# A change to a kernel

A Trainium2 kernel in Tile. Each change is traced through the code before it is run; then its result is given, and at the end why.

## The inputs

The reference program's inputs, by name, type and shape:

~~~text
x: float32 [2, 512, 1024]
ctx_4096: float32 [2, 1024, 1024]
L0_attn_Wq: float32 [1024, 1024]
L0_attn_Wk: float32 [1024, 256]
L0_attn_Wv: float32 [1024, 256]
L0_attn_Wo: float32 [1024, 1024]
L0_xattn_x1_scale: float32 [1]
L0_xattn_x1_zp: float32 [1]
L0_xattn_x2_scale: float32 [1]
L0_xattn_x2_zp: float32 [1]
L0_ffn_weight: float32 [1024, 1024]
L0_ffn_bias: float32 [1024]
~~~

## The kernel

This version passes the check below.

~~~python
from contextlib import ExitStack
import math
import concourse.bass as bass
import concourse.tile as tile
from concourse import mybir
from concourse.masks import make_identity
from concourse._compat import with_exitstack
F32 = mybir.dt.float32
F16 = mybir.dt.float16
BF16 = mybir.dt.bfloat16
I32 = mybir.dt.int32
I16 = mybir.dt.int16
U8 = mybir.dt.uint8
AF = mybir.ActivationFunctionType
ALU = mybir.AluOpType
AX = mybir.AxisListType
PSUM = bass.MemoryType.PSUM
ET = mybir.EngineType
ORDERED = {ET.PE, ET.Activation, ET.DVE, ET.Pool}
B, T, D = 2, 512, 1024
T_ = T
LEAD = 5
ZERO, LN0, LN1, LNP, LNQ = 51.0, 2.5, 18.0, 3.3, 3.4
V0T = (22, 24, 26, 28)
XT = (-9, -8, -7, -6)
V1T = (39, 43, 47, 50)
WD = 1.05
ZB = 36
MB = -12
LNH = (1, 0)
NS = 12
AW, R0, RA, RH, RL = 8.0, 8.9, 11.6, 12.8, 13.9
TB, TC = 19.0, 35.0
SPL, TRN, ROW = 11.3, 12.2, 12.5
PVT = (9.6, 10.8, 12.2, 13.0)
ADD = ((1, 13.0), (2, 15.9), (3, 18.0))
SUM = 21.3
FIN = (22.0, 22.7, 25.0, 26.0, 28.0, 28.9, 30.0)
NT = T // 128
KT = D // 128
NH, NKV, HD = 32, 8, 32
GS = NH // NKV
EPS = 1e-5
NEG = -3.0e38
@with_exitstack
def layer_kernel(
    ctx: ExitStack,
    tc: tile.TileContext,
    x: bass.AP,
    cx: bass.AP,
    wq: bass.AP,
    wk: bass.AP,
    wv: bass.AP,
    wo: bass.AP,
    s1: bass.AP,
    z1: bass.AP,
    s2: bass.AP,
    z2: bass.AP,
    fwt: bass.AP,
    fb: bass.AP,
    cosd: bass.AP,
    sind: bass.AP,
    out: bass.AP,
):
    nc = tc.nc
    V, A, G, PE = nc.vector, nc.scalar, nc.gpsimd, nc.tensor
    A.preload_act_table_set("natural_log_exp_and_others")
    cnt = [0]
    def mk(pool, shape, dt, tag, **k):
        cnt[0] += 1
        return pool.tile(list(shape), dt, tag=tag, name=f"{tag}_{cnt[0]}", **k)
    const = ctx.enter_context(tc.tile_pool(name="const", bufs=1))
    small = ctx.enter_context(tc.tile_pool(name="small", bufs=4))
    big = ctx.enter_context(tc.tile_pool(name="big", bufs=1))
    ps_s = ctx.enter_context(tc.tile_pool(name="ps_s", bufs=2, space=PSUM))
    ps_t = ctx.enter_context(tc.tile_pool(name="ps_t", bufs=2, space=PSUM))
    ps_v = ctx.enter_context(tc.tile_pool(name="ps_v", bufs=3, space=PSUM))
    ps_a = ctx.enter_context(tc.tile_pool(name="ps_a", bufs=1, space=PSUM))
    rawp = ctx.enter_context(tc.tile_pool(name="rawp", bufs=4))
    wp = ctx.enter_context(tc.tile_pool(name="wp", bufs=6))
    identf = mk(const, [128, 128], F32, "identf")
    make_identity(nc, identf)
    ident16 = mk(const, [128, 128], F16, "ident16")
    V.tensor_copy(ident16, identf)
    identb = mk(const, [128, 128], BF16, "identb")
    V.tensor_copy(identb, identf)
    ones = mk(const, [128, 128], F32, "ones")
    V.memset(ones, 1.0)
    onesb = mk(const, [128, 128], BF16, "onesb")
    V.memset(onesb, 1.0)
    nmask = mk(const, [128, 128], BF16, "nmask")
    V.memset(nmask, 0.0)
    G.affine_select(nmask, nmask, pattern=[[-1, 128]], compare_op=ALU.is_ge, fill=NEG, base=0, channel_multiplier=1)
    cosb = mk(const, [128, T], F32, "cosb")
    sinb = mk(const, [128, T], F32, "sinb")
    ctxT = [mk(big, [128, 2, KT, T], F16, f"ctx{b}") for b in range(B)]
    def rstd_of(mv, n=128):
        v = mk(small, [128, 1], F32, "rs_v")
        V.tensor_scalar(v, mv[:, 1:2], EPS, None, ALU.add)
        ln = mk(small, [128, 1], F32, "rs_ln")
        A.activation(ln, v, AF.Ln)
        y = mk(small, [128, 1], F32, "rs_y")
        A.activation(y, ln, AF.Exp, scale=-0.5)
        t = mk(small, [128, 1], F32, "rs_t")
        V.tensor_tensor(t, y, y, ALU.mult)
        V.scalar_tensor_tensor(t, t, -0.5, v, ALU.mult, ALU.mult)
        r = mk(small, [128, 1], F32, "rs_r")
        V.scalar_tensor_tensor(r, t, 1.5, y, ALU.add, ALU.mult)
        return r
    def stats(xt):
        st = mk(small, [128, 2, 6], F32, "bnst")
        for i in range(2):
            V.bn_stats(st[:, i, :], xt[:, i * 512:(i + 1) * 512])
        mv = mk(small, [128, 2], F32, "bnmv")
        V.bn_aggr(mv, st)
        return mv, rstd_of(mv)
    def wload(src):
        sv = src.rearrange("(k p) n -> p k n", p=128)
        raws = []
        for h in range(2):
            raw = mk(rawp, [128, 4, 256], F32, "raw")
            nc.sync.dma_start(out=raw, in_=sv[:, 4 * h:4 * h + 4, :])
            raws.append(raw)
        return raws
    def wsplit_at(T, src, wf, done, n=128, dt=1.0, eng=None, lo_t=None, lead=5.0):
        st = {}
        kk = 512 // n
        np_ = KT // kk
        def load():
            if n == 256:
                st["raws"] = wload(src())
            else:
                raw = mk(rawp, [128, KT, n], F32, "raw")
                nc.sync.dma_start(out=raw, in_=src().rearrange("(k p) n -> p k n", p=128))
                st["raws"] = [raw]
        def raw_(i):
            m = np_ // len(st["raws"])
            return st["raws"][i // m][:, (i % m) * kk:(i % m + 1) * kk, :]
        def out_(j, i):
            return st["w"][j][:, i * kk:(i + 1) * kk, :]
        def square(i):
            if i == 0:
                st["w"] = wf()
                st["ss"] = mk(small, [128, np_], F32, f"w_ss{np_}", bufs=2)
            A.activation(out_(0, i), raw_(i), AF.Square, accum_out=st["ss"][:, i:i + 1])
        def total():
            st["tot"] = mk(ps_s, [128, 512], F32, "s")
            PE.matmul(st["tot"][:, 0:np_], lhsT=ones, rhs=st["ss"], start=True, stop=True)
        def clamp():
            n2 = st["n2"] = mk(small, [128, 1], F32, "w_n2", bufs=2)
            V.tensor_reduce(n2, st["tot"][:, 0:np_], AX.X, ALU.add)
            V.tensor_scalar(n2, n2, 1e-36, 1e38, ALU.max, ALU.min)
        def root():
            ln = mk(small, [128, 1], F32, "w_ln", bufs=2)
            A.activation(ln, st["n2"], AF.Ln)
            st["p"] = mk(small, [128, 1], F32, "w_p", bufs=2)
            A.activation(st["p"], ln, AF.Exp, scale=-0.5)
        def power():
            cnt[0] += 1
            p2 = st["p2"] = const.tile([128, 1], F32, tag=f"w_p2_{cnt[0]}", name=f"w_p2_{cnt[0]}")
            V.tensor_scalar(p2.bitcast(I32), st["p"].bitcast(I32), 0x7F800000, None, ALU.bitwise_and)
            st["sg"] = mk(small, [128, 1], F32, "w_sg", bufs=2)
            V.tensor_scalar(st["sg"], p2, 16384.0, None, ALU.mult)
            done(p2)
        def high(i):
            if eng is None:
                A.activation(out_(0, i), raw_(i), AF.Copy, scale=st["sg"])
            elif eng is V:
                V.tensor_scalar(out_(0, i), raw_(i), st["sg"], None, ALU.mult)
            else:
                G.tensor_scalar(raw_(i), raw_(i), st["sg"], 1.0, ALU.mult, ALU.mult)
                V.tensor_copy(out_(0, i), raw_(i))
        def low(i):
            if eng is G:
                G.tensor_tensor(out_(1, i), raw_(i), out_(0, i), ALU.subtract)
            else:
                V.scalar_tensor_tensor(out_(1, i), raw_(i), st["sg"], out_(0, i), ALU.mult, ALU.subtract)
        at_(T - lead, load)
        for i in range(np_):
            at_(T + dt * i, lambda i=i: square(i))
        e = T + dt * (np_ - 1)
        at_(e + dt + 0.4, total)
        at_(e + dt + 0.6, clamp)
        at_(e + dt + 0.9, root)
        at_(e + dt + 1.2, power)
        for i in range(np_):
            at_(e + dt + 1.5 + dt * i, lambda i=i: high(i))
            at_(e + dt + 2.1 + dt * i if lo_t is None else lo_t[i], lambda i=i: low(i))
    def mm3(ps, wh, wl, ah, al, kt, nk, wside):
        pairs = ((wh, ah), (wl, ah), (wh, al)) if wside else ((ah, wh), (al, wh), (ah, wl))
        for i, (l, r) in enumerate(pairs):
            PE.matmul(ps, lhsT=l, rhs=r, start=(kt == 0 and i == 0), stop=(kt == nk - 1 and i == 2))
    ev = []
    def at_(t, fn):
        ev.append((t, len(ev), fn))
    def flush(end=None):
        todo = sorted((e for e in ev if end is None or e[0] < end), key=lambda v: v[:2])
        ev[:] = [e for e in ev if end is not None and e[0] >= end]
        for _, _, fn in todo:
            fn()
    woT = []
    so = [None] * 4
    def wo_prep(T, h, c, lo_t=None):
        n = 2 * h + c
        cs = slice(c * 256, (c + 1) * 256)
        def half():
            if len(woT) == h:
                woT.append(mk(xnp, [128, 2, KT, 512], F16, "big16"))
            return woT[h][:, 0, :, cs], woT[h][:, 1, :, cs]
        def done(p):
            s = so[n] = const.tile([128, 1], F32, tag=f"so{n}", name=f"so{n}")
            V.tensor_tensor(s, p, wsc["v"], ALU.mult)
            V.reciprocal(s, s)
            V.tensor_scalar(s, s, 2.0 ** -24, None, ALU.mult)
        wsplit_at(T, lambda: wo[:, n * 256:(n + 1) * 256], half, done, n=256, lo_t=lo_t)
    wsc = {}
    sc = mk(const, [128, 4], F32, "sc")
    inv = mk(const, [128, 2], F32, "inv")
    cc = mk(const, [128, 2], F32, "cc")
    cu = mk(const, [128, 2], U8, "cu")
    rr = mk(const, [128, 2], F32, "rr")
    ncc = mk(const, [128, 2], F32, "ncc")
    s12 = mk(const, [128, 4], F32, "s12")
    def scalars():
        for i, a in enumerate((s1, z1, s2, z2)):
            nc.sync.dma_start(out=sc[:, i:i + 1], in_=a.partition_broadcast(128))
        for i in range(2):
            V.reciprocal(inv[:, i:i + 1], sc[:, 2 * i:2 * i + 1])
            V.tensor_copy(cu[:, i:i + 1], sc[:, 2 * i + 1:2 * i + 2])
            V.tensor_copy(cc[:, i:i + 1], cu[:, i:i + 1])
            V.tensor_tensor(rr[:, i:i + 1], sc[:, 2 * i + 1:2 * i + 2], cc[:, i:i + 1], ALU.subtract)
        V.tensor_scalar(ncc, cc, -1.0, None, ALU.mult)
        V.tensor_tensor(s12[:, 0:1], sc[:, 0:1], sc[:, 2:3], ALU.mult)
        V.scalar_tensor_tensor(s12[:, 1:2], rr[:, 0:1], -1.0, s12[:, 0:1], ALU.mult, ALU.mult)
        V.scalar_tensor_tensor(s12[:, 2:3], rr[:, 1:2], -1.0, s12[:, 0:1], ALU.mult, ALU.mult)
        V.tensor_tensor(s12[:, 3:4], rr[:, 0:1], rr[:, 1:2], ALU.mult)
        V.scalar_tensor_tensor(s12[:, 3:4], s12[:, 3:4], float(D), s12[:, 0:1], ALU.mult, ALU.mult)
    NTI = B * NT
    x2s = {}
    tl_st = [{} for _ in range(NTI)]
    def wo_half(i, h, T=None, pool=None, tag="v", wd=WD):
        b, tt = divmod(i, NT)
        st = tl_st[i]
        cols = slice(tt * 128, (tt + 1) * 128)
        pool = ps_v if pool is None else pool
        def begin():
            if h == 0:
                st["xr"] = mk(rawp, [128, D], F32, "raw")
                nc.sync.dma_start(out=st["xr"], in_=x[b, cols, :])
                if b == 0:
                    st["x1"] = mk(wp, [128, D], F32, "w_hl")
                else:
                    if tt == 0:
                        x2s[b] = mk(big, [128, NT, D], F32, "ctx0")
                    st["x1"] = x2s[b][:, tt, :]
        def mm(k):
            if k == 0:
                st["ps", h] = mk(pool, [128, 512], F32, tag)
            mm3(st["ps", h], woT[h][:, 0, k, :], woT[h][:, 1, k, :], ctxT[b][:, 0, k, cols], ctxT[b][:, 1, k, cols], k, KT, False)
        def evac():
            for j in range(2):
                js = slice(h * 512 + j * 256, h * 512 + (j + 1) * 256)
                V.scalar_tensor_tensor(st["x1"][:, js], st["ps", h][:, j * 256:(j + 1) * 256], so[2 * h + j], st["xr"][:, js], ALU.mult, ALU.add)
        if T is None:
            begin()
            for k in range(KT):
                mm(k)
            evac()
            return
        at_(T - 4, begin)
        for k in range(KT):
            at_(T + wd * k, lambda k=k: mm(k))
        at_(T + wd * KT, evac)
    def t_wo(i):
        b, tt = divmod(i, NT)
        st = tl_st[i]
        if "x1" not in st:
            for h in range(2):
                wo_half(i, h)
        st["rt"] = mk(const, [128, 1], F32, f"rt{i}")
        mv, r = stats(st["x1"])
        a1 = mk(small, [128, 2], F32, "a1")
        V.tensor_tensor(a1[:, 0:1], r, inv[:, 0:1], ALU.mult)
        V.tensor_tensor(a1[:, 1:2], mv[:, 0:1], a1[:, 0:1], ALU.mult)
        V.tensor_tensor(a1[:, 1:2], sc[:, 1:2], a1[:, 1:2], ALU.subtract)
        q1u = mk(t1, [128, D], U8, "q8", bufs=2)
        V.tensor_scalar(q1u, st["x1"], a1[:, 0:1], a1[:, 1:2], ALU.mult, ALU.add)
        q1 = mk(t1, [128, D], BF16, "q16", bufs=2)
        rs = mk(small, [128, 1], F32, "rsum")
        A.activation(q1, q1u, AF.Identity, bias=ncc[:, 0:1], accum_out=rs)
        V.tensor_scalar(st["rt"], rs, s12[:, 2:3], s12[:, 3:4], ALU.mult, ALU.add)
        tp = mk(ps_s, [128, KT, 128], BF16, "s")
        for k in range(KT):
            PE.transpose(tp[:, k, :], q1[:, k * 128:(k + 1) * 128], identb)
        if i % 2 == 0:
            st["q1T2"] = mk(wp, [128, 2, KT, 128], BF16, "w_hl")
        st["q1T"] = tl_st[i - i % 2]["q1T2"][:, i % 2]
        A.activation(st["q1T"], tp, AF.Copy)
    xnp = ctx.enter_context(tc.tile_pool(name="xnp", bufs=2))
    with ExitStack() as at:
        kvp = at.enter_context(tc.tile_pool(name="kvp", bufs=1))
        qsp = at.enter_context(tc.tile_pool(name="qsp", bufs=4))
        rp = at.enter_context(tc.tile_pool(name="rp", bufs=2))
        pp = at.enter_context(tc.tile_pool(name="pp", bufs=2))
        kst = mk(kvp, [98, B, NKV, T], F16, "kst")
        vt = mk(kvp, [128, B, NT, NKV * HD], F32, "vt")
        xn = {}
        xts = {}
        def x_load(j):
            xt = xts[j] = mk(pp, [128, D], F32, "p1", bufs=2) if j % 4 < 2 else mk(qsp, [128, D], F32, "qst")
            b, tt = divmod(j, NT)
            nc.sync.dma_start(out=xt, in_=x[b, tt * 128:(tt + 1) * 128, :])
        def ln_at(T, b, tt):
            j = b * NT + tt
            cols = slice(tt * 128, (tt + 1) * 128)
            st = {}
            def a():
                if tt == 0:
                    xn[b] = mk(xnp, [128, 2, KT, T_], F16, "big16")
                s = mk(small, [128, 2, 6], F32, "bnst")
                for i in range(2):
                    V.bn_stats(s[:, i, :], xts[j][:, i * 512:(i + 1) * 512])
                st["mv"] = mk(small, [128, 2], F32, "bnmv")
                V.bn_aggr(st["mv"], s)
                st["v"] = mk(small, [128, 1], F32, "rs_v")
                V.tensor_scalar(st["v"], st["mv"][:, 1:2], EPS, None, ALU.add)
            def b_():
                ln = mk(small, [128, 1], F32, "rs_ln")
                A.activation(ln, st["v"], AF.Ln)
                st["y"] = mk(small, [128, 1], F32, "rs_y")
                A.activation(st["y"], ln, AF.Exp, scale=-0.5)
            def c():
                y, v = st["y"], st["v"]
                t = mk(small, [128, 1], F32, "rs_t")
                V.tensor_tensor(t, y, y, ALU.mult)
                V.scalar_tensor_tensor(t, t, -0.5, v, ALU.mult, ALU.mult)
                r = mk(small, [128, 1], F32, "rs_r")
                V.scalar_tensor_tensor(r, t, 1.5, y, ALU.add, ALU.mult)
                st["r"] = mk(small, [128, 1], F32, "r10")
                V.tensor_scalar(st["r"], r, 1024.0, None, ALU.mult)
            def d():
                V.tensor_scalar(xts[j], xts[j], st["mv"][:, 0:1], st["r"], ALU.subtract, ALU.mult)
            def e():
                st["hi"] = mk(rp, [128, D], F16, ("ro_n", "ro_y")[tt % 2], bufs=1)
                if LNH[b]:
                    A.copy(st["hi"], xts[j])
                else:
                    V.tensor_copy(st["hi"], xts[j])
            def f():
                st["lo"] = mk(pp, [128, D], F16, ("p2", "p3")[tt % 2], bufs=1)
                G.tensor_tensor(st["lo"], xts[j], st["hi"], ALU.subtract)
            def g(n):
                st["tp", n] = mk(ps_t, [128, KT, 128], F16, "t")
                for k in range(KT):
                    PE.transpose(st["tp", n][:, k, :], st[n][:, k * 128:(k + 1) * 128], ident16)
            def h(n):
                if n == "hi":
                    A.activation(xn[b][:, 0, :, cols], st["tp", n], AF.Copy)
                else:
                    V.tensor_copy(xn[b][:, 1, :, cols], st["tp", n])
            for t, fn in ((0, a), (1.4, b_), (1.6, c), (2.1, d), (2.75, e), (3.3, f), (3.4, lambda: g("hi")), (4.8, lambda: h("hi")), (5.2, lambda: g("lo")), (7.4, lambda: h("lo"))):
                at_(T + t, fn)
        def rope_mul(ps, st, i):
            if i == 0:
                st["u"] = mk(rp, [128, T_], F32, "ro_u")
                st["t"] = mk(rp, [128, T_], F32, "ro_s")
            u, t = st["u"], st["t"]
            if i == 0:
                V.tensor_tensor(t[0:64, :], ps[64:128, :], sinb[64:128, :], ALU.mult)
            elif i == 1:
                V.tensor_tensor(t[64:128, :], ps[0:64, :], sinb[0:64, :], ALU.mult)
            else:
                V.tensor_tensor(u, ps, cosb, ALU.mult)
        def rope_add(st):
            G.tensor_tensor(st["u"], st["u"], st["t"], ALU.add)
        def rope_hi(st):
            st["hl"] = mk(rp, [128, 2, T], F16, "ro_hl")
            A.copy(st["hl"][:, 0, :], st["u"])
        def rope_lo(st):
            V.tensor_tensor(st["hl"][:, 1, :], st["u"], st["hl"][:, 0, :], ALU.subtract)
        def proj_at(T, dt, b, wf, pool, tag, fin, sp=1.0, steps=None):
            st = {}
            def piece(k, i):
                if k == 0 and i == 0:
                    st["ps"] = mk(pool, [128, 512], F32, tag)
                w = wf()
                l = w[0 if i != 1 else 1][:, k, :]
                r = xn[b][:, 0 if i < 2 else 1, k, :]
                PE.matmul(st["ps"], lhsT=l, rhs=r, start=(k == 0 and i == 0), stop=(k == KT - 1 and i == 2))
            def tile_(tt):
                if tt == 0:
                    st["ps"] = mk(pool, [128, 512], F32, tag)
                w = wf()
                ts = slice(tt * 128, (tt + 1) * 128)
                for k in range(KT):
                    mm3(st["ps"][:, ts], w[0][:, k, :], w[1][:, k, :], xn[b][:, 0, k, ts], xn[b][:, 1, k, ts], k, KT, True)
            if steps:
                for tt, t in enumerate(steps):
                    at_(t, lambda tt=tt: tile_(tt))
                T = steps[-1] + 1.1 - dt * KT
            else:
                for k in range(KT):
                    for i in range(3):
                        at_(T + dt * (k + i / 3), lambda k=k, i=i: piece(k, i))
            e = T + dt * KT - AW
            for i in range(3):
                at_(e + R0 + sp * i, lambda i=i: rope_mul(st["ps"], st, i))
            d = 2 * (sp - 1)
            at_(e + d + RA, lambda: rope_add(st))
            at_(e + d + RH, lambda: rope_hi(st))
            at_(e + d + RL, lambda: rope_lo(st))
            at_(e + d + RL + 0.1, lambda: fin(st["hl"]))
        def kproj_at(T, dt, b, c, sp=1.0, steps=None):
            def fin(hl):
                gs = slice(4 * c, 4 * c + 4)
                for j in range(3):
                    nc.sync.dma_start(out=kst[32 * j:32 * j + 32, b, gs, :], in_=hl[:, j // 2, :])
            proj_at(T, dt, b, lambda: W["k", c], ps_v, "v", fin, sp, steps)
        def stage_a(T, dt, u, sp=1.0, steps=None):
            g, b = units[u]
            def fin(hl):
                qst = un[u]["qst"] = mk(qsp, [98, GS, T_], F16, "qst")
                for j in range(3):
                    nc.sync.dma_start(out=qst[32 * j:32 * j + 32, :, :], in_=hl[:, j % 2, :])
            proj_at(T, dt, b, lambda: W[g], ps_a, "a", fin, sp, steps)
        def vproj_at(T, b, tt):
            st = {}
            def mm():
                st["ps"] = mk(ps_v, [128, 512], F32, "v")
                for k in range(KT):
                    cols = slice(tt * 128, (tt + 1) * 128)
                    mm3(st["ps"][:, 0:256], W["v"][0][:, k, :], W["v"][1][:, k, :], xn[b][:, 0, k, cols], xn[b][:, 1, k, cols], k, KT, False)
            at_(T, mm)
            at_(T + 2.2, lambda: A.activation(vt[:, b, tt, :], st["ps"][:, 0:256], AF.Copy, scale=2.0 ** -14))
        def stage_b(T, u, sp=1.0):
            g, b = units[u]
            st = un[u]
            st["nm"] = None
            def tile_(j, qt, n, per, h0):
                if j == 0:
                    st["nm"] = mk(small, [128, GS, NT], F32, "nm")
                ps = st["s", j] = mk(ps_s, [128, 512], F32, "s")
                pv = ps[:, 0:per * n].rearrange("p (h n) -> p h n", n=n)
                for h in range(per):
                    PE.matmul(pv[:, h, :], lhsT=st["qst"][0:96, h0 + h, qt * 128:(qt + 1) * 128], rhs=kst[0:96, b, g, 0:n], start=True, stop=False)
                    PE.matmul(pv[:, h, n - 128:n], lhsT=identb, rhs=nmask, start=False, stop=True)
            def reduce_(j, qt, n, per, h0):
                pv = st["s", j][:, 0:per * n].rearrange("p (h n) -> p h n", n=n)
                V.tensor_reduce(st["nm"][:, h0:h0 + per, qt], pv, AX.X, ALU.max, negate=True)
            def split():
                nm = st["nm"].rearrange("p a b -> p (a b)")
                r = st["r"] = mk(small, [128, 2, GS * NT], F16, "rhl")
                V.tensor_scalar(r[:, 0, :], nm, 2.0 ** -15, None, ALU.mult)
                V.scalar_tensor_tensor(r[:, 1, :], nm, 2.0 ** -15, r[:, 0, :], ALU.mult, ALU.subtract)
            def turn():
                st["tp"] = mk(ps_s, [128, 128], F16, "s")
                PE.transpose(st["tp"][0:32, :], st["r"].rearrange("p a b -> p (a b)"), ident16)
            def rows():
                rt = mk(small, [32, 128], F16, "rt")
                A.copy(rt, st["tp"][0:32, :])
                nc.sync.dma_start(out=st["qst"][96:98, :, :], in_=rt)
            j = 0
            for qt in (3, 2, 1, 0):
                n = 128 * (qt + 1)
                per = 512 // n if qt < 2 else 1
                for h0 in range(0, GS, per):
                    a = (j, qt, n, per, h0)
                    at_(T + sp * j, lambda a=a: tile_(*a))
                    at_(T + sp * j + 0.5, lambda a=a: reduce_(*a))
                    j += 1
            e = T + (sp - 1) * j
            at_(e + SPL, split)
            at_(e + TRN, turn)
            at_(e + ROW, rows)
        def stage_c(T, u):
            g, b = units[u]
            st = un[u]
            def tile_(j, kc, q0, n, per, h0):
                ps = st["t", j] = mk(ps_t, [128, 512], F32, "t")
                sv = ps[:, 0:per * n].rearrange("p (h n) -> p h n", n=n)
                for h in range(per):
                    PE.matmul(sv[:, h, :], lhsT=kst[0:98, b, g, q0:q0 + 128], rhs=st["qst"][0:98, h0 + h, q0:T_], start=True, stop=True)
            def exp_(j, kc, q0, n, per, h0):
                if h0 == 0:
                    st["p", kc] = mk(pp, [128, GS, n], F32, f"p{kc}", bufs=2 if kc < 2 else 1)
                sv = st["t", j][:, 0:per * n].rearrange("p (h n) -> p h n", n=n)
                A.activation(st["p", kc][:, h0:h0 + per, :], sv, AF.Exp, scale=W[g, "c"])
            def select(kc):
                d = st["p", kc][:, :, 0:128]
                G.affine_select(d, d, pattern=[[0, GS], [1, 128]], compare_op=ALU.is_ge, fill=0.0, base=0, channel_multiplier=-1)
            def pv(kc):
                q0 = 128 * kc
                if kc == 0:
                    st["pv"] = mk(ps_v, [128, 512], F32, "v")
                for h in range(GS):
                    PE.matmul(st["pv"][32 * h:32 * h + 32, q0:T_], lhsT=vt[:, b, kc, 32 * g:32 * g + 32], rhs=st["p", kc][:, h, :],
                              start=(kc == 0), stop=(kc == NT - 1), tile_position=(0, 32 * h))
            def add(kc):
                q0 = 128 * kc
                G.tensor_tensor(st["p", 0][:, :, q0:T_], st["p", 0][:, :, q0:T_], st["p", kc], ALU.add)
            def sums():
                st["sp"] = mk(ps_v, [128, 512], F32, "v")
                for h in range(GS):
                    PE.matmul(st["sp"][32 * h:32 * h + 32, :], lhsT=ones[:, 0:32], rhs=st["p", 0][:, h, :], start=True, stop=True, tile_position=(0, 32 * h))
            def inv_a():
                st["cn"] = mk(rp, [128, 512], F32, "ro_n", bufs=1)
                A.activation(st["cn"], st["sp"], AF.Ln)
            def inv_b():
                st["y"] = mk(rp, [128, 512], F32, "ro_y", bufs=1)
                A.activation(st["y"], st["cn"], AF.Exp, scale=-1.0)
            def n1():
                V.tensor_tensor(st["cn"], st["sp"], st["y"], ALU.mult)
            def n2():
                V.scalar_tensor_tensor(st["y"], st["cn"], -2.0, st["y"], ALU.add, ALU.mult)
            def n3():
                V.scalar_tensor_tensor(st["cn"], st["pv"], -1.0, st["y"], ALU.mult, ALU.mult)
            def hi_():
                A.copy(ctxT[b][:, 0, g, :], st["cn"])
            def lo_():
                V.tensor_tensor(ctxT[b][:, 1, g, :], st["cn"], ctxT[b][:, 0, g, :], ALU.subtract)
            j = 0
            for kc in range(NT):
                q0 = 128 * kc
                n = T_ - q0
                per = 512 // n if kc > 1 else 1
                for h0 in range(0, GS, per):
                    a = (j, kc, q0, n, per, h0)
                    at_(T + j + 0.6, lambda a=a: tile_(*a))
                    at_(T + j + 0.9, lambda a=a: exp_(*a))
                    j += 1
            for kc, t in enumerate((4.3, 8.3, 10.3, 11.3)):
                at_(T + t, lambda kc=kc: select(kc))
            for kc, t in enumerate(PVT):
                at_(T + t, lambda kc=kc: pv(kc))
            for kc, t in ADD:
                at_(T + t, lambda kc=kc: add(kc))
            at_(T + SUM, sums)
            for d, fn in zip(FIN, (inv_a, inv_b, n1, n2, n3, hi_, lo_)):
                at_(T + d, fn)
        units = [(g, 0) for g in range(LEAD)]
        for g in range(NKV):
            units.append((g, 1))
            if g + LEAD < NKV:
                units.append((g + LEAD, 0))
        un = [{} for _ in units]
        NU = len(units)
        W = {}
        VE = None
        def v_split(T, **k):
            def tile_():
                w = mk(pp, [128, 2, KT, 256], F16, "p0")
                W["v"] = (w[:, 0], w[:, 1])
                return W["v"]
            def done(p):
                wsc["v"] = p
            wsplit_at(T, lambda: wv, tile_, done, n=256, **k)
        def k_split(T, c, **k):
            def tile_():
                if c == 0:
                    W["k"] = mk(pp, [128, 2, 2, KT, 128], F16, "p0")
                W["k", c] = (W["k"][:, c, 0], W["k"][:, c, 1])
                return W["k", c]
            def done(p):
                wsc["k", c] = p
            wsplit_at(T, lambda: wk[:, c * 128:(c + 1) * 128], tile_, done, **k)
        def q_split(T, g, **k):
            def tile_():
                w = mk(wp, [128, 2, KT, 128], F16, "w_hl")
                W[g] = (w[:, 0], w[:, 1])
                return W[g]
            def done(pq):
                cs = const.tile([128, 1], F32, tag=f"cs{g}", name=f"cs{g}")
                t = mk(small, [128, 1], F32, "cst")
                V.tensor_tensor(t, pq, wsc["k", g // 4], ALU.mult)
                V.reciprocal(cs, t)
                V.tensor_scalar(cs, cs, 2.0 ** -20 / math.sqrt(HD), None, ALU.mult)
                W[g, "c"] = cs
            wsplit_at(T, lambda: wq[:, g * 128:(g + 1) * 128], tile_, done, **k)
        Z = -ZERO
        for j in range(NT):
            at_(Z + XT[j], lambda j=j: x_load(j))
            at_(Z + 9 + 2 * j, lambda j=j: x_load(j + NT))
        def tables():
            nc.sync.dma_start(out=cosb, in_=cosd)
            nc.sync.dma_start(out=sinb, in_=sind)
        at_(Z - 5, tables)
        at_(NS * NU - 20, scalars)
        for b in range(B):
            for i in range(2):
                at_(Z + 25 + 2.5 * (2 * b + i), lambda b=b, i=i: G.memset(kst[96:98, b, 4 * i:4 * i + 4], 32768.0))
        for tt in range(NT):
            ln_at(Z + LN0 + LNP * tt, 0, tt)
            ln_at(Z + LN1 + LNQ * tt, 1, tt)
        k_split(Z + 3, 0, dt=0.5, lead=11.5)
        q_split(Z + 5, 0, dt=0.5, lead=12.5)
        v_split(Z + 10, dt=0.5, lead=14.5, eng=VE)
        q_split(Z + 20, 1, dt=0.5, eng=G, lead=8)
        k_split(Z + 26, 1, dt=0.5, eng=G, lead=8)
        q_split(Z + 30, 2, dt=0.5, eng=G, lead=8)
        for tt, t in enumerate(V0T):
            vproj_at(Z + t, 0, tt)
        for tt, t in enumerate(V1T):
            vproj_at(Z + t, 1, tt)
        kproj_at(0, 0.55, 0, 0, 0.5, [Z + LN0 + LNP * tt + 8.3 for tt in range(NT)])
        stage_a(0, 0.55, 0, 0.5, [Z + LN0 + LNP * tt + 8.4 for tt in range(NT)])
        stage_a(Z + 32.6, 0.55, 1, 0.5)
        stage_b(Z + ZB, 0, 0.62)
        kproj_at(Z + 37.4, 0.55, 0, 1, 0.5)
        stage_a(Z + 42, 0.55, 2, 0.5)
        kproj_at(Z + 47, 0.55, 1, 0, 0.5)
        kproj_at(-3, 0.6, 1, 1, 0.5)
        q_split(Z + 34, 3, dt=0.5, eng=G, lead=8)
        q_split(Z + 38, 4, dt=0.5, eng=G, lead=8)
        for g in range(5, NKV):
            u = units.index((g, 0))
            q_split(NS * u - TC - 10 + 0.2, g, lo_t=(NS * u - TC - 5, NS * u - TC - 4))
        for u in range(NU):
            stage_c(NS * u, u)
            if u:
                stage_b(NS * u - TC + TB + (2 if u == 1 else 0), u)
            if u > 2:
                stage_a(NS * u - TC, AW / 8, u)
        e0 = NS * units.index((NKV - 1, 0)) - TC + AW
        wo_prep(e0 + 4.2, 0, 0, lo_t=(e0 + 12, e0 + 13, e0 + 15, e0 + 17))
        wo_prep(e0 + 16.2, 0, 1, lo_t=(e0 + 24, e0 + 25, e0 + 27, e0 + 29))
        e1 = NS * (NU - 1) - TC + AW
        wo_prep(e1 + 4.2, 1, 0)
        wo_prep(e1 + 14.2, 1, 1)
        for tt in range(NT):
            wo_half(tt, 0, e1 + 3.5 + 8.9 * tt, ps_a, "a")
        for tt in range(NT):
            wo_half(tt, 1, NS * NU + 1.5 + 4.6 * tt, ps_a, "a", 0.55)
        flush(MB)
        ms = tc.manual_schedule(engines=ORDERED)
        ms.__enter__()
        flush()
        ms.__exit__(None, None, None)
    t1 = ctx.enter_context(tc.tile_pool(name="t1", bufs=1, reuse_waits="tile"))
    tl = ctx.enter_context(tc.tile_pool(name="tl", bufs=1, reuse_waits="tile"))
    t2 = ctx.enter_context(tc.tile_pool(name="t2", bufs=1, reuse_waits="tile"))
    q2 = []
    colt = []
    def q2_prep(b, part):
        if part == 0:
            q2.append(mk(tl, [128, KT, D], BF16, f"q2_{b}"))
        q = q2[b]
        for c in (2 * part, 2 * part + 1):
            cs = slice(c * 256, (c + 1) * 256)
            for h, raw in enumerate(wload(cx[b][:, cs])):
                u = mk(t2, [128, 4, 256], U8, "cv", bufs=2)
                V.tensor_scalar(u, raw, inv[:, 1:2], sc[:, 3:4], ALU.mult, ALU.add)
                if h:
                    A.activation(q[:, 4 * h:4 * h + 4, cs], u, AF.Identity, bias=ncc[:, 1:2])
                else:
                    G.tensor_scalar(q[:, 4 * h:4 * h + 4, cs], u, ncc[:, 1:2], 1.0, ALU.add, ALU.mult)
    def q2_cols(b):
        ct = mk(tl, [128, D], F32, "colt")
        colt.append(ct)
        for h in range(2):
            hs = slice(h * 512, (h + 1) * 512)
            ps = mk(ps_a, [128, 512], F32, "a")
            for k in range(KT):
                PE.matmul(ps, lhsT=onesb, rhs=q2[b][:, k, hs], start=(k == 0), stop=(k == KT - 1))
            A.activation(ct[:, hs], ps, AF.Copy, scale=s12[:, 1:2])
    fw = mk(tl, [128, KT, D], F16, "fw")
    bq = mk(tl, [128, D], I16, "bq")
    wmx = mk(const, [128, 2, KT], F32, "wmx")
    xmx = mk(const, [128, 2, NTI], F32, "xmx")
    lim = mk(const, [128, 2], F32, "lim")
    def over(v, scale, bias, dst, i):
        for j in range(2):
            d = mk(t2, list(v.shape), BF16, "junk")
            A.activation(d, v, AF.Relu, bias=bias, scale=scale if j == 0 else -scale, accum_out=dst[:, j, i:i + 1])
    def fw_prep(part):
        if part == 0:
            V.memset(lim[:, 0:1], -63.0)
            V.memset(lim[:, 1:2], -2048.0)
            fbt = mk(rawp, [128, D], F32, "raw")
            nc.sync.dma_start(out=fbt, in_=fb.partition_broadcast(128))
            V.tensor_scalar(bq, fbt, 256.0, None, ALU.mult)
        for c in (2 * part, 2 * part + 1):
            cs = slice(c * 256, (c + 1) * 256)
            for h, raw in enumerate(wload(fwt[:, cs])):
                w16 = mk(t2, [128, 4, 256], I16, "cw", bufs=2)
                V.tensor_scalar(w16, raw, 256.0, None, ALU.mult)
                over(raw, 256.0, lim[:, 0:1], wmx, 2 * c + h)
                if h:
                    A.copy(fw[:, 4 * h:4 * h + 4, cs], w16)
                else:
                    G.tensor_copy(fw[:, 4 * h:4 * h + 4, cs], w16)
    def t_xa(i):
        b, tt = divmod(i, NT)
        st = tl_st[i]
        if i == 0:
            x2s[b] = mk(tl, [128, NT, D], F32, "x2s0")
        x2 = st["x2"] = x2s[b][:, tt, :]
        G.tensor_scalar(st["x1"], st["x1"], st["rt"], 1.0, ALU.add, ALU.mult)
        G.tensor_tensor(st["x1"], st["x1"], colt[b], ALU.add)
        for h in range(2):
            hs = slice(h * 512, (h + 1) * 512)
            ps = mk(ps_t, [128, 512], F32, "t")
            for k in range(KT):
                PE.matmul(ps, lhsT=st["q1T"][:, k, :], rhs=q2[b][:, k, hs], start=(k == 0), stop=(k == KT - 1))
            V.scalar_tensor_tensor(x2[:, hs], ps, s12[:, 0:1], st["x1"][:, hs], ALU.mult, ALU.add)
        mv, r = stats(x2)
        r8 = mk(small, [128, 1], F32, "r8")
        V.tensor_scalar(r8, r, 256.0, None, ALU.mult)
        xq = mk(t1, [128, D], I16, "q8", bufs=2)
        V.tensor_scalar(xq, x2, mv[:, 0:1], r8, ALU.subtract, ALU.mult)
        xf = mk(t1, [128, D], F16, "q16", bufs=2)
        A.copy(xf, xq)
        tp = mk(ps_s, [128, KT, 128], F16, "s")
        for k in range(KT):
            PE.transpose(tp[:, k, :], xf[:, k * 128:(k + 1) * 128], ident16)
        st["xqT"] = mk(t2, [128, KT, 128], F16, "xqT", bufs=2)
        A.activation(st["xqT"], tp, AF.Copy)
        over(xq, 1.0, lim[:, 1:2], xmx, i)
    def t_ffn(i):
        b, tt = divmod(i, NT)
        st = tl_st[i]
        ot = mk(rawp, [128, D], F32, "raw")
        for h in range(2):
            hs = slice(h * 512, (h + 1) * 512)
            ps = mk(ps_v, [128, 512], F32, "v") if h else mk(ps_a, [128, 512], F32, "a")
            for k in range(KT):
                PE.matmul(ps, lhsT=st["xqT"][:, k, :], rhs=fw[:, k, hs], start=(k == 0), stop=(k == KT - 1))
            o1 = mk(t2, [128, 512], I16, "o1", bufs=2)
            A.activation(o1, ps, AF.Copy, scale=2.0 ** -8, bias=-255.0 / 512.0)
            V.tensor_tensor(o1, o1, bq[:, hs], ALU.add)
            V.scalar_tensor_tensor(ot[:, hs], o1, 2.0 ** -8, st["x2"][:, hs], ALU.mult, ALU.add)
            if i == NTI - 1:
                nc.sync.dma_start(out=out[b, tt * 128:(tt + 1) * 128, hs], in_=ot[:, hs])
        if i < NTI - 1:
            nc.sync.dma_start(out=out[b, tt * 128:(tt + 1) * 128, :], in_=ot)
    q2_prep(0, 0)
    q2_prep(0, 1)
    for i in range(4):
        t_wo(i)
    q2_cols(0)
    t_wo(4)
    fw_prep(0)
    t_xa(0)
    t_wo(5)
    fw_prep(1)
    t_xa(1)
    t_wo(6)
    q2_prep(1, 0)
    t_xa(2)
    t_ffn(0)
    t_wo(7)
    q2_prep(1, 1)
    t_xa(3)
    t_ffn(1)
    q2_cols(1)
    for i in range(4, NTI + 2):
        if i < NTI:
            t_xa(i)
        t_ffn(i - 2)
    fl = mk(small, [128, 2], F32, "fl")
    V.tensor_reduce(fl[:, 0:1], wmx, AX.XY, ALU.max)
    V.tensor_reduce(fl[:, 1:2], xmx, AX.XY, ALU.max)
    V.tensor_scalar(fl, fl, 0.0, None, ALU.is_gt)
    fp = mk(ps_a, [128, 512], F32, "a")
    PE.matmul(fp[:, 0:2], lhsT=ones, rhs=fl, start=True, stop=True)
    fi = mk(small, [128, 1], I32, "fi")
    fs = mk(small, [128, 1], F32, "fs")
    V.tensor_reduce(fs, fp[:, 0:2], AX.X, ALU.add)
    V.tensor_copy(fi, fs)
    wide = nc.values_load(fi[0:1, 0:1], min_val=0, max_val=256)
    with tc.If(wide > 0):
        wh = mk(tl, [128, KT, D], BF16, "q2_0")
        wl = mk(tl, [128, KT, D], BF16, "q2_1")
        sA = mk(xnp, [128, 8, 512], F32, "big16")
        sB = mk(xnp, [128, 4, D], BF16, "big16")
        def wrap24(v, t, n=24):
            m = 2.0 ** n
            V.tensor_scalar(t, v, m / 2, -m, ALU.is_ge, ALU.mult)
            V.tensor_tensor(v, v, t, ALU.add)
            V.tensor_scalar(t, v, -m / 2, m, ALU.is_lt, ALU.mult)
            V.tensor_tensor(v, v, t, ALU.add)
        for c in range(4):
            cs = slice(c * 256, (c + 1) * 256)
            for h, raw in enumerate(wload(fwt[:, cs])):
                w16 = mk(t1, [128, D], I16, "q8", bufs=2)
                V.tensor_scalar(w16, raw.rearrange("p a b -> p (a b)"), 256.0, None, ALU.mult)
                ks = slice(4 * h, 4 * h + 4)
                r = mk(t2, [128, D], I16, "cw", bufs=2)
                V.tensor_scalar(r, w16, 2.0 ** -8, None, ALU.mult)
                rv_, wv_ = r.rearrange("p (a b) -> p a b", b=256), w16.rearrange("p (a b) -> p a b", b=256)
                V.tensor_copy(wh[:, ks, cs], rv_)
                V.scalar_tensor_tensor(wl[:, ks, cs], rv_, -256.0, wv_, ALU.mult, ALU.add)
        for i in range(NTI):
            b, tt = divmod(i, NT)
            x2 = x2s[b][:, tt, :]
            mv, r = stats(x2)
            r8 = mk(small, [128, 1], F32, "r8")
            V.tensor_scalar(r8, r, 256.0, None, ALU.mult)
            xq = mk(t1, [128, D], I16, "q8", bufs=2)
            V.tensor_scalar(xq, x2, mv[:, 0:1], r8, ALU.subtract, ALU.mult)
            xr_ = mk(t2, [128, D], I16, "cw", bufs=2)
            V.tensor_scalar(xr_, xq, 2.0 ** -8, None, ALU.mult)
            V.tensor_copy(sB[:, 0, :], xr_)
            V.scalar_tensor_tensor(sB[:, 1, :], xr_, -256.0, xq, ALU.mult, ALU.add)
            for j in range(2):
                tp = mk(ps_s, [128, KT, 128], BF16, "s")
                for k in range(KT):
                    PE.transpose(tp[:, k, :], sB[:, j, k * 128:(k + 1) * 128], identb)
                A.activation(sB[:, 2 + j, :], tp.rearrange("p a b -> p (a b)"), AF.Copy)
            ot = mk(rawp, [128, D], F32, "raw")
            for h in range(2):
                hs = slice(h * 512, (h + 1) * 512)
                acc = []
                for n, (j, w) in enumerate(((0, wh), (0, wl), (1, wh), (1, wl))):
                    ps = mk(ps_v, [128, 512], F32, "v") if n < 2 else mk(ps_t, [128, 512], F32, "t")
                    for k in range(KT):
                        PE.matmul(ps, lhsT=sB[:, 2 + j, k * 128:(k + 1) * 128], rhs=w[:, k, hs], start=(k == 0), stop=(k == KT - 1))
                    acc.append(ps)
                S, L, t, d = sA[:, 0, :], sA[:, 1, :], sA[:, 2, :], sA[:, 3, :]
                ri = sA[:, 4, :].bitcast(I32)
                V.tensor_scalar(ri, acc[0], 2.0 ** -16, None, ALU.mult)
                V.tensor_copy(S, ri)
                V.scalar_tensor_tensor(S, S, -65536.0, acc[0], ALU.mult, ALU.add)
                wrap24(S, t, 16)
                V.scalar_tensor_tensor(S, S, 256.0, acc[1], ALU.mult, ALU.add)
                wrap24(S, t)
                V.tensor_copy(L, acc[2])
                wrap24(L, t)
                V.tensor_tensor(S, S, L, ALU.add)
                wrap24(S, t)
                V.tensor_scalar(ri, acc[3], 2.0 ** -8, None, ALU.mult)
                V.tensor_copy(L, ri)
                V.scalar_tensor_tensor(d, L, -256.0, acc[3], ALU.mult, ALU.add)
                V.tensor_scalar(d, d, 0.0, None, ALU.is_lt)
                V.tensor_tensor(L, L, d, ALU.subtract)
                V.tensor_tensor(S, S, L, ALU.add)
                wrap24(S, t)
                o1 = mk(t2, [128, 512], I16, "o1", bufs=2)
                V.tensor_copy(o1, S)
                V.tensor_tensor(o1, o1, bq[:, hs], ALU.add)
                V.scalar_tensor_tensor(ot[:, hs], o1, 2.0 ** -8, x2[:, hs], ALU.mult, ALU.add)
            nc.sync.dma_start(out=out[b, tt * 128:(tt + 1) * 128, :], in_=ot)
def kernel(**inputs):
    import numpy as np
    import concourse.bacc as bacc
    from concourse.bass_utils import run_bass_kernel_spmd as run
    inv_freq = (np.float32(1.0) / np.power(np.float32(500000.0), np.arange(0, HD, 2, dtype=np.float32) / np.float32(HD))).astype(np.float32)
    freqs = (np.arange(T, dtype=np.float32)[:, None] * inv_freq[None, :]).astype(np.float32)
    cos = np.cos(freqs).T.astype(np.float32)
    sin = np.sin(freqs).T.astype(np.float32)
    down = np.float32(2.0 ** -14)
    cos_t = np.repeat(np.concatenate([cos, cos], 0), 4, axis=0) * down
    sin_t = np.repeat(np.concatenate([sin, -sin], 0), 4, axis=0) * down
    by_dim = lambda w: np.ascontiguousarray(np.asarray(w).reshape(D, -1, 4, HD).transpose(0, 1, 3, 2).reshape(D, -1))
    f = lambda n: np.ascontiguousarray(inputs[n])
    arrs = [
        ("x", f("x")), ("ctx", f("ctx_4096")), ("wq", by_dim(inputs["L0_attn_Wq"])), ("wk", by_dim(inputs["L0_attn_Wk"])), ("wv", f("L0_attn_Wv")),
        ("wo", f("L0_attn_Wo")), ("s1", f("L0_xattn_x1_scale")), ("z1", f("L0_xattn_x1_zp")), ("s2", f("L0_xattn_x2_scale")),
        ("z2", f("L0_xattn_x2_zp")), ("fwt", np.ascontiguousarray(np.asarray(inputs["L0_ffn_weight"]).T)), ("fb", f("L0_ffn_bias")),
        ("cos", cos_t), ("sin", sin_t),
    ]
    nc = bacc.Bacc("TRN2", target_bir_lowering=False, num_devices=1)
    arrays, args = {}, []
    for n, a in arrs:
        arrays[f"in_{n}_dram"] = a
        args.append(nc.dram_tensor(f"in_{n}_dram", a.shape, mybir.dt.from_np(a.dtype), kind="ExternalInput").ap())
    args.append(nc.dram_tensor("out_0_dram", (B, T, D), F32, kind="ExternalOutput").ap())
    with tile.TileContext(nc, schedule_with_timeline_sim=True) as tc:
        layer_kernel(tc, *args)
    r = run(nc, [arrays], core_ids=[0])
    return r.results[0]["out_0_dram"]
~~~

## The check

Each version is built for the chip and then run in the instruction-level simulator with its race detector on. The run must end, and the outputs must be finite and agree with the reference within bounds. A version can fail by a data race, a semaphore race, a deadlock, NaN or inf, wrong values, a read of memory that it has not written, or a refusal by the build. The simulator fills memory that was never written with NaN and refuses most reads of bytes that still belong to an earlier tile. Tile gives a tile its slot at its first write; tiles of one tag take their slots in the order in which the code first writes them, while other ready work may be reordered; a deadlock over slots is found when the kernel is built.

## Change 1, to the kernel above

~~~diff
--- before.py
+++ after.py
@@ -245,14 +245,13 @@
         pool = ps_v if pool is None else pool
         def begin():
             if h == 0:
-                st["xr"] = mk(rawp, [128, D], F32, "raw")
-                nc.sync.dma_start(out=st["xr"], in_=x[b, cols, :])
                 if b == 0:
                     st["x1"] = mk(wp, [128, D], F32, "w_hl")
                 else:
                     if tt == 0:
                         x2s[b] = mk(big, [128, NT, D], F32, "ctx0")
                     st["x1"] = x2s[b][:, tt, :]
+                nc.sync.dma_start(out=st["x1"], in_=x[b, cols, :])
         def mm(k):
             if k == 0:
                 st["ps", h] = mk(pool, [128, 512], F32, tag)
@@ -260,7 +259,7 @@
         def evac():
             for j in range(2):
                 js = slice(h * 512 + j * 256, h * 512 + (j + 1) * 256)
-                V.scalar_tensor_tensor(st["x1"][:, js], st["ps", h][:, j * 256:(j + 1) * 256], so[2 * h + j], st["xr"][:, js], ALU.mult, ALU.add)
+                V.scalar_tensor_tensor(st["x1"][:, js], st["ps", h][:, j * 256:(j + 1) * 256], so[2 * h + j], st["x1"][:, js], ALU.mult, ALU.add)
         if T is None:
             begin()
             for k in range(KT):
@@ -584,7 +583,6 @@
             nc.sync.dma_start(out=cosb, in_=cosd)
             nc.sync.dma_start(out=sinb, in_=sind)
         at_(Z - 5, tables)
-        at_(NS * NU - 20, scalars)
         for b in range(B):
             for i in range(2):
                 at_(Z + 25 + 2.5 * (2 * b + i), lambda b=b, i=i: G.memset(kst[96:98, b, 4 * i:4 * i + 4], 32768.0))
@@ -624,8 +622,8 @@
         wo_prep(e0 + 4.2, 0, 0, lo_t=(e0 + 12, e0 + 13, e0 + 15, e0 + 17))
         wo_prep(e0 + 16.2, 0, 1, lo_t=(e0 + 24, e0 + 25, e0 + 27, e0 + 29))
         e1 = NS * (NU - 1) - TC + AW
-        wo_prep(e1 + 4.2, 1, 0)
-        wo_prep(e1 + 14.2, 1, 1)
+        wo_prep(e1 + 4.2, 1, 0, lo_t=(e1 + 15, e1 + 18, e1 + 20, e1 + 22))
+        wo_prep(e1 + 14.2, 1, 1, lo_t=(e1 + 27, e1 + 30, e1 + 32, e1 + 34))
         for tt in range(NT):
             wo_half(tt, 0, e1 + 3.5 + 8.9 * tt, ps_a, "a")
         for tt in range(NT):
@@ -635,6 +633,7 @@
         ms.__enter__()
         flush()
         ms.__exit__(None, None, None)
+    scalars()
     t1 = ctx.enter_context(tc.tile_pool(name="t1", bufs=1, reuse_waits="tile"))
     tl = ctx.enter_context(tc.tile_pool(name="tl", bufs=1, reuse_waits="tile"))
     t2 = ctx.enter_context(tc.tile_pool(name="t2", bufs=1, reuse_waits="tile"))
~~~

### Trace

1. Diff in order.
 - `begin`: the `xr` tile (pool `rawp`, tag "raw") goes. The x rows are loaded by DMA straight into `st["x1"]`: tag "w_hl" of `wp` for b=0, a slice of "ctx0" in `big` for b=1.
 - `evac`: the addend is now `st["x1"][:, js]`, which is also the output.
 - The `scalars` event at NS*NU-20 = 172 goes; `scalars()` is called after `ms.__exit__`.
 - `wo_prep(…, 1, 0)` and `(…, 1, 1)` get explicit `lo_t`, moving the writes of `woT[1]`'s low half and the last reads of their raws.

2. Is `x1` loaded before `evac` reads it, and only once? `begin` runs for both halves, but everything sits under `if h == 0`. For i=0: e1 = 12*15-35+8 = 153, T = 156.5, DMA at 152.5, evac at 156.5+8.4 = 164.9. For i=3: T = 183.2, DMA at 179.2, evac at 191.6. Half 1 starts at 193.5, evacuates at 197.9, and writes columns 512 to 1023, which still hold x. Half 0 touches only columns 0 to 511. No half is added twice, and the second `begin` does not reload.

3. Is the in-place operation legal? `scalar_tensor_tensor` takes one PSUM tensor, a [128,1] SBUF scalar, and an SBUF tensor at the address of the output. The Trainium skill's PSUM page allows one PSUM tensor input for VectorE; there is one. The skill warns of overlapping in-place work when a single source is split over two ports; here the ranges coincide exactly and a PSUM operand rules out the two-port mode. Each element is read before its own result is written.

4. When does the earlier first write get a "w_hl" slot? bufs=6. First-write order is W[0..7], then x1_0..x1_3, then the q1T2 tiles. x1_0 is the ninth and takes W[2]'s slot; x1_3, the twelfth, takes W[5]'s. The last readers are `stage_a` for (2,1), u=9, 73 to 81; (3,1), u=11, 97 to 105; (4,1), u=12, 109 to 117; (5,1), u=13, 121 to 129. All precede 152.5 and none depends on an x1. W[7] is first written at 75.2, so its place before x1_0 stands. q1T2_0 and q1T2_2 take the slots of W[6] and W[7]; q1T2_4 takes x1_0's, whose last reader is in `t_xa(0)`, called before `t_wo(4)`. q1T2_6 takes q1T2_0's, read last in `t_xa(1)`, called before `t_wo(6)`. No cycle.

5. For b=1, does the DMA overwrite `ctxT[0]`? `x2s[1]` is [128,4,1024] F32, 16 KiB, in tag "ctx0", bufs=1, where `ctxT[0]` (2*8*512*2 = 16 KiB) lived. Its readers are the b=0 `wo_half` matmuls, the last before 212, all inside the ordered section. `t_wo(4)` writes afterwards, and the slot release carries the wait. Trips i=5 to 7 load disjoint slices; `wo_half(i, 1)` loads nothing more.

6. The new `lo_t`. With n=256, kk=2 and np_=4, so four entries fit. c=0: T = e1+4.2, highs at e1+9.7 to e1+12.7, lows at e1+15, 18, 20, 22. c=1: highs at e1+19.7 to e1+22.7, lows at e1+27, 30, 32, 34. Every low follows its high. The last is at 187, before the first half-1 matmul at 193.5 reads `woT[1][:, 1]`.

7. Can longer-held raws block? c=0 holds two "raw" slots from 152.2 to 175, c=1 two from 162.2 to 187: four in all, and bufs=4. With `xr` gone no other raw is first written in that span; the next are in `q2_prep`, after the section. `w_sg` has bufs=2: c=0's is read to e1+22, c=1's is written at e1+19.4 into the other slot, whose tile was last read at e0+29 = 122.

8. Is any scalar read before the moved `scalars()`? `wo_prep`'s `done` uses `wsc["v"]`; `evac` uses `so`; the attention stages use `W[g, "c"]`. `inv`, `sc`, `ncc` and `s12` are read only in `t_wo`, `q2_prep`, `q2_cols` and `t_xa`, all traced after the call. The tiles come from `const`, still open, and Tile orders the loads before the VectorE reads.

9. Remaining names: `st["xr"]` has no other reader, and `"x1" not in st` in `t_wo` still separates b=0 from b=1. No space is added.

10. Weighing: no fault followed from a step. The riskiest new access is the DMA into `x1` at T-4; it is closed by `if h == 0` and by the "w_hl" slots free by 129. The forecast is a pass.

Verdict before the run: it passes the check (chance of passing: 88 in 100).

### Result

The version passed the check.

## Why change 1 passed

A near version deadlocked:

~~~text
DeadlockException: Deadlock detected!
Tile raw_844_4015 (needed by I-4016, InstDMACopy from kernel.py::122) is waiting for a slot of tag 'raw' of pool 'rawp' (bufs=4); all of that tag's slots are held by raw_799_3829, raw_801_3837, raw_835_3983, raw_843_4013.
Tile t_878_4172 (needed by I-4173, InstMatmult from kernel.py::482) is waiting for a slot of tag 't' of pool 'ps_t' (bufs=2); all of that tag's slots are held by t_872_4146, t_876_4161.
If the tiles on a line above must be live at the same time, raise bufs= for their tag or give some of them another tag.
  line 867, in kernel: with tile.TileContext(nc, schedule_with_timeline_sim=True) as tc:
~~~

From that version to this one:

~~~diff
--- before.py
+++ after.py
@@ -246,6 +246,4 @@
         def begin():
             if h == 0:
-                st["xr"] = mk(rawp, [128, D], F32, "raw")
-                nc.sync.dma_start(out=st["xr"], in_=x[b, cols, :])
                 if b == 0:
                     st["x1"] = mk(wp, [128, D], F32, "w_hl")
@@ -254,4 +252,5 @@
                         x2s[b] = mk(big, [128, NT, D], F32, "ctx0")
                     st["x1"] = x2s[b][:, tt, :]
+                nc.sync.dma_start(out=st["x1"], in_=x[b, cols, :])
         def mm(k):
             if k == 0:
@@ -261,5 +260,5 @@
             for j in range(2):
                 js = slice(h * 512 + j * 256, h * 512 + (j + 1) * 256)
-                V.scalar_tensor_tensor(st["x1"][:, js], st["ps", h][:, j * 256:(j + 1) * 256], so[2 * h + j], st["xr"][:, js], ALU.mult, ALU.add)
+                V.scalar_tensor_tensor(st["x1"][:, js], st["ps", h][:, j * 256:(j + 1) * 256], so[2 * h + j], st["x1"][:, js], ALU.mult, ALU.add)
         if T is None:
             begin()
~~~

The weak place is the four-slot tag "raw" of `rawp` inside the ordered section. The later `lo_t` hold the raws of `wo_prep(…, 1, 0)` to e1+18 = 171 and e1+22 = 175, and those of `(…, 1, 1)` to 183 and 187. With x loaded by `nc.sync.dma_start(out=st["x1"], …)`, these four are the tag's only live tiles in that span.

The near version kept `xr` there. xr of tile 0 (152.5) and tile 1 (161.4) live until half 1's `evac`, 197.9 at the earliest, leaving two slots. The second preparation's first raw gets the slot freed at 171. Its second, likely raw_844_4015 (numbered right after raw_843_4013), needs the first preparation's second raw, released by lows at 173 and 175. But `clamp` at 171.8 precedes those on VectorE; it needs `total`, which needs the ScalarE squares at 169.2 and 170.2, which read raw_844. That closes the cycle. The held tiles fit: likely 801 and 835 are xr, 799 the older raw. The wait of t_878_4172 is likely a consequence: `exp_` stands behind a blocked `square`.

The deciding rule comes from code and message: ordered engines plus `bufs=4`. The kernel before the change also had `xr`, but its default lows ended at 166.3, before `clamp`.

On a chip. No chip run of this version is shown, and a pass in the simulator leaves that open.

The trace in hindsight. The forecast was right. Step 7 decided it: "With `xr` gone no other raw is first written in that span", so four tiles meet four slots; the recounted times agree. It did not ask what order would have closed a cycle.

Step 4 is false in "called before `t_wo(4)`": the code calls `t_wo(4)`, then `fw_prep(0)`, then `t_xa(0)`. So q1T2_4 waits for readers traced later, and "No cycle" was not shown by that sentence. Those calls lie outside the manual schedule, in an unchanged order, and the passing run settles that no deadlock arises there in this build. Step 5 leaves out a reader of `ctxT[0]`: `lo_` in `stage_c` reads its high half, for the last b=0 unit at 150, inside the ordered section, so its conclusion stands. No step rested on left-out lines.

To carry over. When late reads are moved later in an engine-ordered section, count the live tiles of their tag together with long-lived ones such as `xr`. Then check whether the releasing instruction stands behind one that needs the waiting tile.
